# Pacing of the indirect row gathers on the gpsimd queue, in the edge phase and in the layers' low-step path

A Trainium2 kernel in raw Bass, reviewed for correctness before it was run.

## The reference

~~~python
import numpy as np
import jax
import jax.numpy as jnp
def _softmax(x, axis=-1):
    return jax.nn.softmax(x, axis=axis)
def _gelu(x):
    return jax.nn.gelu(x, approximate=True)
def _silu(x):
    return jax.nn.silu(x)
def _sigmoid(x):
    return jax.nn.sigmoid(x)
def _layernorm(x, axis=-1, eps=1e-05):
    m = jnp.mean(x, axis=axis, keepdims=True)
    v = jnp.var(x, axis=axis, keepdims=True)
    return (x - m) / jnp.sqrt(v + eps)
def _scatter_add(tgt, idx, src, axis=0):
    return tgt.at[idx].add(src)
def _segment_sum(src, seg, n):
    return jax.ops.segment_sum(src, seg, n)
kernel_name = 'mk_gnn_resnorm_d4_gnn_r8_a3efae'
def setup_inputs(seed: int=0):
    np.random.seed(seed)
    _w = jnp.asarray
    def _rec_inputs():
        import jax
        import jax.numpy as jnp
        _gk = jax.random.key(seed)
        x = -0.000202 + 1 * jax.random.normal(jax.random.fold_in(_gk, 1), (6250, 128), jnp.float32)
        _s = jax.random.randint(jax.random.fold_in(_gk, 2), (50000,), 0, 6250, jnp.int32)
        _d = jax.random.randint(jax.random.fold_in(_gk, 3), (50000,), 0, 6250, jnp.int32)
        _loop = jnp.arange(6250, dtype=jnp.int32)
        src = jnp.concatenate([_s, _d, _loop])
        dst = jnp.concatenate([_d, _s, _loop])
        _o = jnp.argsort(dst, stable=True)
        src = src[_o]
        dst = dst[_o]
        edge_attr_64 = 0.000167468 + 1.0002 * jax.random.normal(jax.random.fold_in(_gk, 11), (106250, 64), jnp.float32)
        edge_weight = jax.random.uniform(jax.random.fold_in(_gk, 13), (106250,), jnp.float32, 0.0, 0.999998)
        return (x, src, dst, edge_attr_64, edge_weight)
    x, src, dst, edge_attr_64, edge_weight = _rec_inputs()
    def _L0_gnn_setup():
        import jax, jax.numpy as jnp
        import numpy as np
        N_NODES = 6250
        N_EDGES = 80000
        NODE_DIM = 128
        EDGE_DIM = 64
        HIDDEN_DIM = 128
        key = jax.random.key(seed)
        ks = jax.random.split(key, 12)
        x = jax.random.normal(ks[0], (N_NODES, NODE_DIM), dtype=jnp.float32)
        edge_index = jax.random.randint(ks[1], (2, N_EDGES), 0, N_NODES, dtype=jnp.int64)
        edge_attr = jax.random.normal(ks[2], (N_EDGES, EDGE_DIM), dtype=jnp.float32)
        fan1 = NODE_DIM + EDGE_DIM
        W1 = jax.random.normal(ks[3], (HIDDEN_DIM, fan1), dtype=jnp.float32) / np.sqrt(fan1)
        b1 = jnp.zeros((HIDDEN_DIM,), dtype=jnp.float32)
        W2 = jax.random.normal(ks[4], (HIDDEN_DIM, HIDDEN_DIM), dtype=jnp.float32) / np.sqrt(HIDDEN_DIM)
        b2 = jnp.zeros((HIDDEN_DIM,), dtype=jnp.float32)
        Wih = jax.random.normal(ks[5], (3 * NODE_DIM, HIDDEN_DIM), dtype=jnp.float32) / np.sqrt(HIDDEN_DIM)
        bih = jnp.zeros((3 * NODE_DIM,), dtype=jnp.float32)
        Whh = jax.random.normal(ks[6], (3 * NODE_DIM, NODE_DIM), dtype=jnp.float32) / np.sqrt(NODE_DIM)
        bhh = jnp.zeros((3 * NODE_DIM,), dtype=jnp.float32)
        return {'x': x, 'edge_index': edge_index, 'edge_attr': edge_attr, 'W1': W1, 'b1': b1, 'W2': W2, 'b2': b2, 'Wih': Wih, 'bih': bih, 'Whh': Whh, 'bhh': bhh}
    _L0_gnn_all = _L0_gnn_setup()
    _L0_gnn_in = {k: v for k, v in _L0_gnn_all.items() if k in ('W1', 'b1', 'W2', 'b2', 'Wih', 'bih', 'Whh', 'bhh')}
    del _L0_gnn_all
    def _L1_gnn_setup():
        import jax, jax.numpy as jnp
        import numpy as np
        def _augment_edges(edge_index, num_nodes):
            src0, dst0 = (edge_index[0], edge_index[1])
            loop = jnp.arange(num_nodes, dtype=edge_index.dtype)
            src = jnp.concatenate([src0, dst0, loop])
            dst = jnp.concatenate([dst0, src0, loop])
            return (src, dst)
        key = jax.random.key(seed)
        k1, k2, k3 = jax.random.split(key, 3)
        N, E, D_IN, D_OUT = (12500, 125000, 128, 128)
        x = jax.random.normal(k1, (N, D_IN), dtype=jnp.float32)
        edge_index = jax.random.randint(k2, (2, E), 0, N, dtype=jnp.int64)
        W = jax.random.normal(k3, (D_OUT, D_IN), dtype=jnp.float32) * (1.0 / np.sqrt(D_IN))
        bias = jnp.zeros((D_OUT,), dtype=jnp.float32)
        return {'x': x, 'edge_index': edge_index, 'W': W, 'bias': bias, 'num_nodes': N}
    _L1_gnn_all = _L1_gnn_setup()
    _L1_gnn_in = {k: v for k, v in _L1_gnn_all.items() if k in ('W', 'bias')}
    del _L1_gnn_all
    def _L2_gnn_setup():
        import jax, jax.numpy as jnp
        import numpy as np
        N = 6250
        E = 100000
        D_IN = 128
        D_OUT = 128
        key = jax.random.key(seed)
        k1, k2, k3 = jax.random.split(key, 3)
        seq = jax.random.normal(k1, (N, D_IN), dtype=jnp.float32)
        edge_index = jax.random.randint(k2, (2, E), 0, N, dtype=jnp.int32)
        W = jax.random.normal(k3, (D_IN, D_OUT), dtype=jnp.float32) * (1.0 / np.sqrt(D_IN))
        b = jnp.zeros((D_OUT,), dtype=jnp.float32)
        prelu_w = jnp.full((1,), 0.25, dtype=jnp.float32)
        return {'seq': seq, 'edge_index': edge_index, 'W': W, 'b': b, 'prelu_w': prelu_w}
    _L2_gnn_all = _L2_gnn_setup()
    _L2_gnn_in = {k: v for k, v in _L2_gnn_all.items() if k in ('W', 'b', 'prelu_w')}
    del _L2_gnn_all
    def _L3_gnn_setup():
        import jax, jax.numpy as jnp
        import numpy as np
        N_NODES = 6250
        N_EDGES = 100000
        IN_C, HID, OUT_C = (128, 256, 128)
        def _gcn_norm(edge_index, edge_weight, n_nodes):
            loop = jnp.arange(n_nodes, dtype=edge_index.dtype)
            src = jnp.concatenate([edge_index[0], loop])
            dst = jnp.concatenate([edge_index[1], loop])
            w = jnp.concatenate([edge_weight, jnp.ones((n_nodes,), edge_weight.dtype)])
            deg = jax.ops.segment_sum(w, dst, num_segments=n_nodes)
            dinv = jnp.where(deg > 0, deg ** (-0.5), 0.0)
            norm = dinv[src] * w * dinv[dst]
            return (src, dst, norm)
        def _gcn_conv(x, W, b, src, dst, norm, n_nodes):
            m = x @ W
            msg = m[src] * norm[:, None]
            out = jax.ops.segment_sum(msg, dst, num_segments=n_nodes)
            return out + b
        key = jax.random.key(seed)
        ks = jax.random.split(key, 10)
        x = jax.random.normal(ks[0], (N_NODES, IN_C), dtype=jnp.float32)
        edge_index = jax.random.randint(ks[1], (2, N_EDGES), 0, N_NODES, dtype=jnp.int64)
        edge_weight = jax.random.uniform(ks[2], (N_EDGES,), dtype=jnp.float32)
        def glorot(k, fan_in, fan_out):
            lim = (6.0 / (fan_in + fan_out)) ** 0.5
            return jax.random.uniform(k, (fan_in, fan_out), minval=-lim, maxval=lim, dtype=jnp.float32)
        W1 = glorot(ks[3], IN_C, HID)
        b1 = jnp.zeros((HID,), jnp.float32)
        W2 = glorot(ks[4], HID, HID)
        b2 = jnp.zeros((HID,), jnp.float32)
        W3 = glorot(ks[5], HID, OUT_C)
        b3 = jnp.zeros((OUT_C,), jnp.float32)
        return {'x': x, 'edge_index': edge_index, 'edge_weight': edge_weight, 'W1': W1, 'b1': b1, 'W2': W2, 'b2': b2, 'W3': W3, 'b3': b3}
    _L3_gnn_all = _L3_gnn_setup()
    _L3_gnn_in = {k: v for k, v in _L3_gnn_all.items() if k in ('W1', 'b1', 'W2', 'b2', 'W3', 'b3')}
    del _L3_gnn_all
    return {'x': x, 'src': src, 'dst': dst, 'edge_attr_64': edge_attr_64, 'edge_weight': edge_weight, 'L0_gnn_W1': _L0_gnn_in['W1'], 'L0_gnn_b1': _L0_gnn_in['b1'], 'L0_gnn_W2': _L0_gnn_in['W2'], 'L0_gnn_b2': _L0_gnn_in['b2'], 'L0_gnn_Wih': _L0_gnn_in['Wih'], 'L0_gnn_bih': _L0_gnn_in['bih'], 'L0_gnn_Whh': _L0_gnn_in['Whh'], 'L0_gnn_bhh': _L0_gnn_in['bhh'], 'L1_gnn_W': _L1_gnn_in['W'], 'L1_gnn_bias': _L1_gnn_in['bias'], 'L2_gnn_W': _L2_gnn_in['W'], 'L2_gnn_b': _L2_gnn_in['b'], 'L2_gnn_prelu_w': _L2_gnn_in['prelu_w'], 'L3_gnn_W1': _L3_gnn_in['W1'], 'L3_gnn_b1': _L3_gnn_in['b1'], 'L3_gnn_W2': _L3_gnn_in['W2'], 'L3_gnn_b2': _L3_gnn_in['b2'], 'L3_gnn_W3': _L3_gnn_in['W3'], 'L3_gnn_b3': _L3_gnn_in['b3']}
def reference(x, src, dst, edge_attr_64, edge_weight, L0_gnn_W1, L0_gnn_b1, L0_gnn_W2, L0_gnn_b2, L0_gnn_Wih, L0_gnn_bih, L0_gnn_Whh, L0_gnn_bhh, L1_gnn_W, L1_gnn_bias, L2_gnn_W, L2_gnn_b, L2_gnn_prelu_w, L3_gnn_W1, L3_gnn_b1, L3_gnn_W2, L3_gnn_b2, L3_gnn_W3, L3_gnn_b3):
    import jax
    import jax.numpy as jnp
    def _L0_gnn_ref(x, edge_index, edge_attr, W1, b1, W2, b2, Wih, bih, Whh, bhh):
        import jax, jax.numpy as jnp
        import numpy as np
        N_NODES = 6250
        N_EDGES = 80000
        NODE_DIM = 128
        EDGE_DIM = 64
        HIDDEN_DIM = 128
        src, dst = (edge_index[0], edge_index[1])
        msg_in = jnp.concatenate([x[src], edge_attr], axis=-1)
        h = jax.nn.relu(msg_in @ W1.T + b1)
        messages = h @ W2.T + b2
        agg = jax.ops.segment_sum(messages, dst, num_segments=x.shape[0])
        gi = agg @ Wih.T + bih
        gh = x @ Whh.T + bhh
        i_r, i_z, i_n = jnp.split(gi, 3, axis=-1)
        h_r, h_z, h_n = jnp.split(gh, 3, axis=-1)
        r = jax.nn.sigmoid(i_r + h_r)
        z = jax.nn.sigmoid(i_z + h_z)
        n = jnp.tanh(i_n + r * h_n)
        return (1.0 - z) * n + z * x
    def _L1_gnn_ref(x, edge_index, W, bias, num_nodes):
        import jax, jax.numpy as jnp
        import numpy as np
        def _augment_edges(edge_index, num_nodes):
            src0, dst0 = (edge_index[0], edge_index[1])
            loop = jnp.arange(num_nodes, dtype=edge_index.dtype)
            src = jnp.concatenate([src0, dst0, loop])
            dst = jnp.concatenate([dst0, src0, loop])
            return (src, dst)
        src, dst = _augment_edges(edge_index, num_nodes)
        ones = jnp.ones(dst.shape[0], dtype=x.dtype)
        deg = jax.ops.segment_sum(ones, dst, num_segments=num_nodes)
        dis = jnp.where(deg > 0, jax.lax.rsqrt(jnp.maximum(deg, 1.0)), 0.0)
        norm = dis[src] * dis[dst]
        messages = x[src] * norm[:, None]
        agg = jax.ops.segment_sum(messages, dst, num_segments=num_nodes)
        out = agg @ W.T + bias
        return jax.nn.relu(out)
    def _L2_gnn_ref(seq, edge_index, W, b, prelu_w):
        import jax, jax.numpy as jnp
        import numpy as np
        N = 6250
        E = 100000
        D_IN = 128
        D_OUT = 128
        n = seq.shape[0]
        xW = seq @ W
        loop = jnp.arange(n, dtype=edge_index.dtype)
        row = jnp.concatenate([edge_index[0], loop])
        col = jnp.concatenate([edge_index[1], loop])
        deg = jax.ops.segment_sum(jnp.ones_like(col, dtype=xW.dtype), col, num_segments=n)
        dinv = jnp.where(deg > 0, jax.lax.rsqrt(deg), 0.0)
        norm = dinv[row] * dinv[col]
        msg = xW[row] * norm[:, None]
        out = jax.ops.segment_sum(msg, col, num_segments=n)
        out = out + b
        return jnp.where(out > 0, out, prelu_w[0] * out)
    def _L3_gnn_ref(x, edge_index, edge_weight, W1, b1, W2, b2, W3, b3):
        import jax, jax.numpy as jnp
        import numpy as np
        N_NODES = 6250
        N_EDGES = 100000
        IN_C, HID, OUT_C = (128, 256, 128)
        def _gcn_norm(edge_index, edge_weight, n_nodes):
            loop = jnp.arange(n_nodes, dtype=edge_index.dtype)
            src = jnp.concatenate([edge_index[0], loop])
            dst = jnp.concatenate([edge_index[1], loop])
            w = jnp.concatenate([edge_weight, jnp.ones((n_nodes,), edge_weight.dtype)])
            deg = jax.ops.segment_sum(w, dst, num_segments=n_nodes)
            dinv = jnp.where(deg > 0, deg ** (-0.5), 0.0)
            norm = dinv[src] * w * dinv[dst]
            return (src, dst, norm)
        def _gcn_conv(x, W, b, src, dst, norm, n_nodes):
            m = x @ W
            msg = m[src] * norm[:, None]
            out = jax.ops.segment_sum(msg, dst, num_segments=n_nodes)
            return out + b
        n = x.shape[0]
        src, dst, norm = _gcn_norm(edge_index, edge_weight, n)
        h = jax.nn.relu(_gcn_conv(x, W1, b1, src, dst, norm, n))
        h = jax.nn.relu(_gcn_conv(h, W2, b2, src, dst, norm, n))
        return _gcn_conv(h, W3, b3, src, dst, norm, n)
    edge_index = jnp.stack([src, dst])
    x = _layernorm(x + _L0_gnn_ref(x, edge_index, edge_attr_64, L0_gnn_W1, L0_gnn_b1, L0_gnn_W2, L0_gnn_b2, L0_gnn_Wih, L0_gnn_bih, L0_gnn_Whh, L0_gnn_bhh), axis=-1)
    x = _layernorm(x + _L1_gnn_ref(x, edge_index, L1_gnn_W, L1_gnn_bias, 6250), axis=-1)
    x = _layernorm(x + _L2_gnn_ref(x, edge_index, L2_gnn_W, L2_gnn_b, L2_gnn_prelu_w), axis=-1)
    x = _layernorm(x + _L3_gnn_ref(x, edge_index, edge_weight, L3_gnn_W1, L3_gnn_b1, L3_gnn_W2, L3_gnn_b2, L3_gnn_W3, L3_gnn_b3), axis=-1)
    return x
_drawn_inputs = setup_inputs
def setup_inputs(seed=0):
    import zlib
    import numpy as np
    out = dict(_drawn_inputs(seed))
    spreads = {'L0_gnn_b1': (0.0, 0.1),
     'L0_gnn_b2': (0.0, 0.1),
     'L0_gnn_bih': (0.0, 0.521),
     'L0_gnn_bhh': (0.0, 0.708),
     'L1_gnn_bias': (0.0, 0.1),
     'L2_gnn_b': (0.0, 0.1),
     'L3_gnn_b1': (0.0, 0.1),
     'L3_gnn_b2': (0.0, 0.1),
     'L3_gnn_b3': (0.0, 0.1)}
    factors = {'edge_weight': 3.372}
    for name, (base, spread) in spreads.items():
        noise = np.random.default_rng([zlib.crc32(name.encode()), seed]).standard_normal(out[name].shape)
        drawn = base * np.exp(spread * noise) if base else spread * noise
        out[name] = jnp.asarray(drawn.astype(out[name].dtype))
    for name, factor in factors.items():
        out[name] = (out[name] * factor).astype(out[name].dtype)
    return out
~~~

## The kernel before

This version passed the check below.

Parts that the change does not touch are left out, as marked.

~~~python
from contextlib import ExitStack
import concourse.bass as bass
from concourse import mybir
P = 128
N = 6250
E = 106250
FD = 128
ED = 64
HID = 256
NB = (N + P - 1) // P
NP = NB * P
TS = 16
STEPS = -(-E // (P * TS))
T = STEPS * TS
TR = -(-T // P) * P
TH = 4
W = 64
HS = T // TH
RING = 8
PAD_NODE = N
CB = 7
CHUNKS = NB // CB
EPS = 1e-5
VT = 20
NK = (NB + 1) // 2
NV = 5
SUBS = -(-NK // 2)
HALF = 7
SORT_AT = 4
STAGES = 3
GB = 4
GROUPS = -(-NB // GB)
CHK = 7
CHKS = NB // CHK
LOWS = (16, 24)
LAP = 4 * GB * P
PER_GROUP = 17
EARLY_BY, LATE_BY = 1, 18
FAR = 1e6
# ... lines 40 to 44 left out
ALU = mybir.AluOpType
ACT = mybir.ActivationFunctionType
AX = mybir.AxisListType
# ... lines 48 to 50 left out
class Chain:
    def __init__(self, eng, sem):
        self.eng, self.sem, self.n = eng, sem, 0
    def step(self, ins):
        self.n += 1
        ins.then_inc(self.sem, 1)
        self.eng.wait_ge(self.sem, self.n)
def wait_apart(eng, sem, value, passed):
    eng.wait_ge(sem, value)
    eng.sem_inc(passed, 1)
def taken_by(eng, sem, value):
    eng.wait_ge(sem, value)
    eng.sem_clear(sem)
def taken_gathered(pool, sem, value):
    pool.wait_ge(sem, value)
    pool.dma_reset(range(sem.num, sem.num + 1))
    pool.sem_clear(sem)
def per_row(col, n):
    return col.unsqueeze(2).to_broadcast([col.shape[0], col.shape[1], n])
# ... lines 70 to 74 left out
def build(nc, a, out):
    with ExitStack() as ctx:
        def sb(name, shape, dt=F32, c=ctx):
            return c.enter_context(nc.sbuf_tensor(name, shape, dt))
        def ps(name, shape, c):
            return c.enter_context(nc.psum_tensor(name, shape, F32))
        phase_sems = []
        def sem(name):
            phase_sems.append(nc.alloc_semaphore(name=name))
# ... lines 84 to 89 left out
        p_table = nc.dram_tensor("p_table", [NP, FD], F32).ap()
        tables = [nc.dram_tensor(f"x_table{i}", [NP, 3 * FD], BF16).ap() for i in range(2)]
        tables += [nc.dram_tensor("x_table2", [NP, FD], F32).ap()]
        h_table = nc.dram_tensor("h_table", [NP, HID], F32).ap()
        m_table = nc.dram_tensor("m_table", [NP, FD], F32).ap()
        counts_fwd = nc.dram_tensor("counts_fwd", [NB, P, NP], BF16).ap()
        counts_rev = nc.dram_tensor("counts_rev", [NB, P, NP], BF16).ap()
        weights_fwd = nc.dram_tensor("weights_fwd", [NB, P, NP], F32).ap()
        left_rec = nc.dram_tensor("left_rec", [P, T, 8], F32).ap()
        left_sum = nc.dram_tensor("left_sum", [P, 2, NP], F32).ap()
# ... lines 100 to 124 left out
        l3b1, l3b2 = (biases[:, 3 * FD + i * HID:3 * FD + (i + 1) * HID] for i in range(2))
        prelu = biases[:, 3 * FD + 2 * HID:3 * FD + 2 * HID + 1]
        x = sb("x", [P, NB, FD])
        rows_a = sb("rows_a", [P, 3 * NP // 2])
# ... lines 129 to 151 left out
        with ExitStack() as c:
# ... lines 153 to 162 left out
            with ExitStack() as c0:
# ... lines 164 to 204 left out
                XQ = 4
                xt_in = [sem(f"xt_in{q}") for q in range(XQ)]
                PG = [(j, min(4, NB - j)) for j in range(0, NB, 4)]
                x_cut = [min(NB, 4 * -(-len(PG) * q // XQ)) * P for q in range(XQ + 1)]
                p_cut = [0, 4, 7, 10, len(PG)]
                with nc.Block() as block:
# ... lines 211 to 238 left out
                    @block.gpsimd
                    def _(pool):
                        nc.gpsimd.iota(iota_i[:], [[1, 2 * P]], base=0, channel_multiplier=0).then_inc(iotas, 1)
                        nc.gpsimd.iota(row_i[:], [[1, 1]], base=0, channel_multiplier=1).then_inc(iotas, 1)
                        nc.gpsimd.memset(acc[:], 0.0).then_inc(cleared, 1)
                        nc.gpsimd.memset(placed[:], 0.0).then_inc(cleared, 1)
                        nc.gpsimd.memset(deg_left[:], 0.0).then_inc(cleared, 1)
                        pool.wait_ge(cleared, 3)
                    @block.scalar
                    def _(act):
# ... lines 249 to 264 left out
                    def _(dve):
                        chain = Chain(dve, a_dve)
                        V = nc.vector
# ... lines 268 to 404 left out
            hot_w = arena[:, 4 * P * HALF:16 * P * HALF].rearrange("p (h v k c) -> p h v k c", h=2, v=3, c=P)
            ring = x_room[:, 0:RING * TH * FD].rearrange("p (q e) -> p q e", q=RING)
            msg = x_room[:, RING * TH * FD:(RING + 4) * TH * FD].rearrange("p (q e) -> p q e", q=4)
            edge = rows_a[0:ED + 1, 8 * P * HALF:8 * P * HALF + 4 * TH * P].rearrange("p (h e) -> p h e", h=2)
            hot = sb("hot", [P, 4, TH, W], F32, c)
# ... lines 410 to 424 left out
            hots_ready, filled, evicted = sem("hots_ready"), sem("filled"), sem("evicted")
            gathered = [sem(f"gathered{q}") for q in range(RING)]
            edge_in = [sem(f"edge_in{h}") for h in range(2)]
            edge_mul, pre_done, msg_done, passed = sem("edge_mul"), sem("pre_done"), sem("msg_done"), sem("passed")
            hot_ready, step_sum, added = sem("hot_ready"), sem("step_sum"), sem("added")
            staged_out = [sem(f"staged_out{q}") for q in range(STAGES)]
            rec_copied, rec_moved, nodes_in, xt_ahead = sem("rec_copied"), sem("rec_moved"), sem("nodes_in"), sem("xt_ahead")
            count_ready, counted = sem("count_ready"), sem("counted")
            UN = NB * SUBS
            NARROW = LOWS[0]
# ... lines 435 to 448 left out
            EVENTS = HS + 4
# ... lines 450 to 463 left out
            with nc.Block() as block:
                @block.vector
                def _(dve):
                    chain = Chain(dve, b_dve)
                    V = nc.vector
# ... lines 469 to 532 left out
                    def message_sum(j):
                        if j >= 4:
                            dve.wait_ge(step_sum, j // 2 - 1)
                        V.tensor_tensor(hot[:, j % 4], per_block(iota_row[:, 0:W], TH),
                                        per_row(local0[:, j * TH:(j + 1) * TH], W), ALU.is_equal).then_inc(hot_ready, 1)
                        dve.wait_ge(gathered[j % RING], 16 * TH * (j // RING + 1))
                        dve.wait_ge(edge_mul, j + 1)
                        V.tensor_tensor(msg[:, j % 4], pm[:, j % 2], ring[:, j % RING], ALU.add).then_inc(pre_done, 1)
                    def add_sums(i):
                        ats = [dve.value_load(first_i[0:1, 2 * i + h:2 * i + h + 1], min_val=0, max_val=NP) for h in range(2)]
# ... lines 543 to 609 left out
                def _(pe):
# ... lines 611 to 693 left out
                        e = at_place.get(place(u, s))
                        if e is not None:
                            if e < HS:
                                edge_part(e)
                            if e >= 4 and e % 2 == 0:
                                sum_part((e - 4) // 2)
                    DEG = 64 + 4 * NB
                    nc.tensor.matmul(ps_deg[:, 0:DEG], zero[:, 0:P], zero[:, 0:DEG], start=True, stop=False)
                    ranks(0)
                    sort(0)
                    ranks(1)
                    for u in range(NB):
                        for s in range(HALF):
                            if s == SORT_AT and u + 1 < NB:
                                sort(u + 1)
                            blocks(u * SUBS + s)
                            first_layer(u, s)
                        for s in range(HALF, SUBS):
                            blocks(u * SUBS + s)
                            if s == HALF + 2 and u + 2 < NB:
                                ranks(u + 2)
                            first_layer(u, s)
                    nc.tensor.matmul(ps_deg[:, 0:DEG], zero[:, 0:P], zero[:, 0:DEG], start=False, stop=True).then_inc(filled, 1)
                    pe.wait_ge(count_ready, 1)
                    nc.tensor.matmul(ps_sort[:, 0:4], ones[:], total[:, 0:4], start=True, stop=True).then_inc(counted, 1)
                @block.scalar
                def _(act):
                    for n in range(UN):
                        (u, s), q = divmod(n, SUBS), n % STAGES
                        w = sub_cols(s)
                        if n >= STAGES:
                            act.wait_ge(staged_out[q], 16 * sum(stores(i) for i in range(q, n, STAGES)))
                        for j, k in enumerate(sub_pairs(s)):
                            f = fill_of(u, s, j)
                            if u < NARROW:
                                break
                            act.wait_ge(filled, f + 1)
                            n_col = min(2 * P, NP - k * 2 * P)
                            nc.scalar.copy(st_cnt[:, q, :, j * 2 * P:j * 2 * P + n_col], ps_mat[:, f % 3, :].rearrange(
                                "p (d c) -> p d c", d=2)[:, :, 0:n_col]).then_inc(evicted, 1)
                        f = fill_of(u, s, 2)
                        act.wait_ge(filled, f + 1)
                        to = st_cnt[:, q, 1, 0:w] if u < NARROW else st_wt[:, q, 0:w]
                        nc.scalar.copy(to, ps_mat[:, f % 3, 0:w]).then_inc(evicted, 1)
                        if place(u, s) is not None:
                            e = behind(place(u, s), 4, 6)
                            if e is not None and e < HS:
                                act.wait_ge(pre_done, e + 1)
                                nc.scalar.activation(msg[:, e % 4], msg[:, e % 4], ACT.Relu).then_inc(msg_done, 1)
                    act.wait_ge(filled, fills_before(NB) + 1)
                    nc.scalar.copy(rec[:, :, 7], weight[:]).then_inc(rec_copied, 1)
                    act.wait_ge(rec_copied, 1)
                @block.gpsimd
                def _(pool):
                    for j in range(HS):
                        if j >= RING:
                            wait_apart(pool, pre_done, j - RING + 1, passed)
                        for t in range(TH):
                            pool.indirect_dma_start(
                                ring[:, j % RING, t * FD:(t + 1) * FD], None, p_table,
                                bass.IndirectOffsetOnAxis(src_i[:, j * TH + t:j * TH + t + 1].bitcast(U32), 0)
                            ).then_inc(gathered[j % RING], 16)
                    pool.wait_ge(filled, fills_before(NB) + 1)
                    nc.gpsimd.tensor_copy(rec[:, :, 0].bitcast(I32), src_i[:]).then_inc(rec_moved, 1)
                    nc.gpsimd.tensor_copy(rec[:, :, 1].bitcast(I32), dst_i[:]).then_inc(rec_moved, 1)
                    pool.wait_ge(rec_moved, 2)
                @block.sync
                def _(sp):
                    def edges(i):
                        if i >= 2:
                            sp.wait_ge(edge_mul, 2 * i - 2)
                        sp.dma_start(edge[:, i % 2, :], a["edge_feat"][:, i * 2 * TH * P:(i + 1) * 2 * TH * P]
                                     ).then_inc(edge_in[i % 2], 16)
                    edges(0)
                    edges(1)
                    for n in range(UN):
                        (u, s), q = divmod(n, SUBS), n % STAGES
                        cols = slice(s * 4 * P, s * 4 * P + sub_cols(s))
                        sp.wait_ge(evicted, fill_of(u, s, 2) + 1)
                        sp.dma_start(counts_rev[u, :, cols], st_cnt[:, q, 1, 0:sub_cols(s)]).then_inc(staged_out[q], 16)
                        if u >= NARROW:
                            sp.dma_start(counts_fwd[u, :, cols], st_cnt[:, q, 0, 0:sub_cols(s)]).then_inc(staged_out[q], 16)
                            sp.dma_start(weights_fwd[u, :, cols], st_wt[:, q, 0:sub_cols(s)]).then_inc(staged_out[q], 16)
                        e = at_place.get(place(u, s))
                        if e is not None and e >= 2 and e % 2 == 0 and e // 2 + 1 < HS // 2:
                            edges(e // 2 + 1)
                    for q in range(STAGES):
                        sp.wait_ge(staged_out[q], 16 * sum(stores(i) for i in range(q, UN, STAGES)))
                    sp.wait_ge(added, HS // 2)
                    sp.dma_start(x[:], a["x_nodes"]).then_inc(nodes_in, 16)
                    sp.wait_ge(edge_mul, HS)
                    sp.wait_ge(filled, fills_before(NB) + 1)
                    for h in range(2):
                        sp.dma_start(xt_early[h], a["x_feat"][:, h * CB * P:(h + 1) * CB * P]).then_inc(xt_ahead, 16)
                    sp.wait_ge(nodes_in, 16)
                    sp.wait_ge(xt_ahead, 32)
            clear_sems()
            with ExitStack() as c2:
                rec_t = sb("rec_t", [P, 8], F32, c2)
                near = sb("near", [P, 3], F32, c2)
                done_hot = hot_s[:].rearrange("p h j c -> p (h j c)").bitcast(F32)
                hot2 = done_hot[:, 0:3 * P].rearrange("p (q c) -> p q c", q=3)
                edge1, row1 = done_hot[0:ED + 1, 3 * P:4 * P], done_hot[:, 4 * P:4 * P + FD]
                rest_in, rest_go, rest_rows, rest_edge = sem("rest_in"), sem("rest_go"), sem("rest_rows"), sem("rest_edge")
                rest_hot, rest_mul, rest_msg, rest_used = sem("rest_hot"), sem("rest_mul"), sem("rest_msg"), sem("rest_used")
                rest_near, rest_got = sem("rest_near"), sem("rest_got")
                rest_round, rest_read, d_dve = sem("rest_round"), sem("rest_read"), sem("d_dve")
                root_in, root_out, passed2 = sem("root_in"), sem("root_out"), sem("passed2")
                def rest_loop(eng, a_tile, at_start, at_end):
                    rounds = eng.value_load(left_i[0:1, 1:2], min_val=1, max_val=NB)
                    tiles = eng.value_load(left_i[0:1, 3:4], min_val=1, max_val=T)
# ... lines 805 to 811 left out
                with nc.Block() as block:
# ... lines 813 to 819 left out
                    @block.gpsimd
                    def _(pool):
                        def a_tile(v, t):
                            taken_by(pool, rest_go, 1)
                            pool.sem_inc(passed2, 1)
                            pool.indirect_dma_start(row1, None, p_table,
                                                    bass.IndirectOffsetOnAxis(rec_t[:, 0:1].bitcast(U32), 0)
                                                    ).then_inc(rest_rows, 16)
                            taken_gathered(pool, rest_rows, 16)
                            pool.sem_inc(rest_got, 1)
                        rest_loop(pool, a_tile, nothing, nothing)
                    @block.tensor
                    def _(pe):
# ... lines 833 to 856 left out
                    def _(dve):
                        chain = Chain(dve, d_dve)
                        V = nc.vector
# ... lines 860 to 908 left out
        with ExitStack() as c:
# ... lines 910 to 921 left out
            with nc.Block() as block:
# ... lines 923 to 978 left out
                def _(dve):
                    chain = Chain(dve, d_dve)
                    V = nc.vector
# ... lines 982 to 1029 left out
        def layer(name, kind, K, Fo, given, mats, self_n, dis_in, bias, dis_out, wts, table, table_out, made, stored, slots,
                  lows, spare):
            both = len(mats) == 2
            exact = kind not in ("relu", "prelu")
            weighted = exact
            stats = [given] if exact else [given[:, q] for q in range(3)]
            MDT = F32 if exact else BF16
            two = kind == "hidden2"
            wide = K * P
            RDT, row_n = (F32, wide) if exact else (BF16, 3 * P)
# ... lines 1040 to 1051 left out
            FIRST, LATER = 1, (3, 5)
            weights = [min(GB, NB - g * GB) if p else 0 for p, g in enumerate(products) for _ in range(CHKS)]
            usable = sum(weights) - (0 if kind == "prelu" else CHKS - LATER[0] + 1) * weights[-1]
            beside = [[] for _ in weights]
            so_far = 0
# ... lines 1057 to 1076 left out
            TASKS = len(tasks)
            ENDS = starts[-1] + 5
# ... lines 1079 to 1082 left out
            FINISH = 1 if kind in ("hidden", "hidden2") else 2
            RL = 3 if two else 4
            HL = 2 if two else 4
            pas = 1 if two else 3
            with ExitStack() as c:
                mat = sb(f"mat_{name}", [P, slots, GB, CHK, P], MDT, c)
                REVS = 3
# ... lines 1090 to 1095 left out
                own = None if exact else sb(f"own_{name}", [P, 2, GB, P], F32, c)
                ys = 1 if kind in ("hidden", "hidden2") else 2
                y2 = sb(f"y_{name}", [P, ys, GB, Fo], F32, c)
                t1 = None if kind in ("hidden", "hidden2") else sb(f"t1_{name}", [P, GB, Fo], F32, c)
                small = sb(f"small_{name}", [P, 4, GB], F32, c)
                y_t = sb(f"yt_{name}", [P, 2, GB * P], F32, c) if two else None
                acc = sb(f"acc_{name}", [P, K, span + W], F32, c)
                room = spare[:, 0:RL * TH * wide] if exact else spare[:, 0:RL * TH * row_n // 2].bitcast(BF16)
                ring = room.rearrange("p (q t f) -> p q t f", q=RL, t=TH)
                hot = sb(f"hot_{name}", [P, HL, TH, W], BF16, c)
                split = sb(f"split_{name}", [P, 2, 3, TH, wide], BF16, c) if exact else None
# ... lines 1107 to 1116 left out
                po = ps(f"po_{name}", [P, 2, K, 512], c)
                pcs = 1 if exact and kind != "last" else 2
                pc = ps(f"pc_{name}", [P, pcs, Fo * GB], c)
                pw = ps(f"pw_{name}", [P, 512], c) if two else None
# ... lines 1121 to 1132 left out
                rows_out = [sem(f"rows_out_{name}{q}") for q in range(2)]
                gathered = [sem(f"gathered_{name}{q}") for q in range(RL)]
                hot_ready, step_sum, added = sem(f"hot_ready_{name}"), sem(f"step_sum_{name}"), sem(f"added_{name}")
                rest_in, rest_rows, rest_near, rest_hot = (sem(f"rest_in_{name}"), sem(f"rest_rows_{name}"),
# ... lines 1137 to 1139 left out
                rest_go, rest_got, rest_keep, rest_free = (sem(f"rest_go_{name}"), sem(f"rest_got_{name}"),
                                                           sem(f"rest_keep_{name}"), sem(f"rest_free_{name}"))
                passed = sem(f"passed_{name}")
                high_ready, high_off = sem(f"high_ready_{name}"), sem(f"high_off_{name}")
                mid_ready, planes_ready = sem(f"mid_ready_{name}"), sem(f"planes_ready_{name}")
                near_at = 4 if both else 5 + lows
                EARLY = 2 if exact else CHKS + 1
                assert exact or sum(len(js) for js in beside[:EARLY - 1]) <= RL
                def blocks_in(g):
                    return min(GB, NB - g * GB)
                def nodes_of(g):
                    return slice(g * GB, g * GB + blocks_in(g))
                def is_low(g):
                    return g * GB < low_n
                def rest_counts(eng):
                    rounds = eng.value_load(left_i[0:1, 0:1], min_val=1, max_val=NB)
                    tiles = eng.value_load(left_i[0:1, 2:3], min_val=1, max_val=T)
                    return rounds, tiles
                def at_task(n):
                    return [(f, n - at) for f, at in enumerate(starts) if 0 <= n - at < 5]
                def steps_at(n):
                    return beside[n] if n < len(beside) else []
                with nc.Block() as block:
                    @block.sync
                    def _(sp):
                        for p, g in enumerate(products):
                            nb = blocks_in(g)
                            for ch in range(CHKS):
                                n = p * CHKS + ch
                                if has_fwd[p]:
                                    m = fwd_before[n]
                                    q = m % slots
                                    if m >= slots:
                                        sp.wait_ge(chunk_used, fwd_chunks[m - slots] + 1)
                                    sp.dma_start(mat[:, q, 0:nb].rearrange("p d s c -> p d (s c)"),
                                                 mats[0][g * GB:g * GB + nb, :, ch * CHK * P:(ch + 1) * CHK * P].rearrange(
                                                     "d p m -> p d m")).then_inc(mat_in[q], 16)
                                if both:
                                    if n >= REVS:
                                        if has_fwd[(n - REVS) // CHKS]:
                                            sp.wait_ge(chunk_ready, fwd_before[n - REVS] + 1)
                                        else:
                                            sp.wait_ge(chunk_used, n - REVS + 1)
                                    sp.dma_start(rev[:, n % REVS, :, 0:nb * P],
                                                 mats[1][ch * CHK:(ch + 1) * CHK, :, g * GB * P:(g * GB + nb) * P].rearrange(
                                                     "s p m -> p s m")).then_inc(rev_in[n % REVS], 16)
                    @block.gpsimd
                    def _(pool):
                        def rest():
                            rounds, tiles = rest_counts(pool)
                            def a_round(v):
                                def a_tile(t):
                                    taken_by(pool, rest_go, 1)
                                    pool.sem_inc(passed, 1)
                                    for q in range(kinds):
                                        at = kinds - 1 - q
                                        pool.indirect_dma_start(
                                            row2[:, q, :], None, table,
                                            bass.IndirectOffsetOnAxis(rec_t[:, at:at + 1].bitcast(U32), 0)
                                        ).then_inc(rest_rows, 16)
                                    taken_gathered(pool, rest_rows, 16 * kinds)
                                    pool.sem_inc(rest_got, 1)
                                reg_loop(pool, tiles, a_tile)
                            reg_loop(pool, rounds, a_round)
                        def rows_of_step(j):
                            if j >= RL:
                                wait_apart(pool, planes_ready if exact else step_sum, j - RL + 1, passed)
                            for t in range(TH):
                                pool.indirect_dma_start(
                                    ring[:, j % RL, t, :], None, table,
                                    bass.IndirectOffsetOnAxis(low_src[:, j * TH + t:j * TH + t + 1].bitcast(U32), 0)
                                ).then_inc(gathered[j % RL], 16)
                        ahead = 0 if exact else RL
                        for j in range(ahead):
                            rows_of_step(j)
                        rest()
                        for j in range(ahead, low_js):
                            rows_of_step(j)
                    @block.tensor
                    def _(pe):
                        free_at_first(pe, rest_used)
                        def rest():
                            rounds, tiles = rest_counts(pe)
                            def a_round(v):
                                def a_tile(t):
                                    taken_by(pe, rest_got, 1)
                                    taken_by(pe, rest_hot, kinds)
                                    for q in range(kinds):
                                        for k in range(row_n // P):
                                            o = k if exact else 0
                                            mm = nc.tensor.matmul(pl[:, o * P:(o + 1) * P], row2[:, q, k * P:(k + 1) * P],
                                                                  hot2[:, q, :], start=False, stop=False)
                                    mm.then_inc(rest_used, 1)
                                taken_by(pe, rest_read, 1)
                                nc.tensor.matmul(pl[:, 0:wide], zero[:, 0:P], zero[:, 0:wide], start=True, stop=False)
                                reg_loop(pe, tiles, a_tile)
                                nc.tensor.matmul(pl[:, 0:wide], zero[:, 0:P], zero[:, 0:wide], start=False,
                                                 stop=True).then_inc(rest_round, 1)
                            reg_loop(pe, rounds, a_round)
                            taken_by(pe, rest_read, 1)
                        def half_step(j):
                            pe.wait_ge(hot_ready, j + 1)
                            if exact:
                                pe.wait_ge(planes_ready, j + 1)
                            else:
                                pe.wait_ge(gathered[j % RL], 16 * TH * (j // RL + 1))
                            if j >= pas:
                                pe.wait_ge(added, j - pas + 1)
                            for k in range(K):
                                for t in range(TH):
                                    for v in range(3):
                                        rows = split[:, j % 2, v, t, k * P:(k + 1) * P] if exact else ring[:, j % RL, t, v * P:(v + 1) * P]
                                        mm = nc.tensor.matmul(pa[:, j % pas, k * W:(k + 1) * W], rows, hot[:, j % HL, t, :],
                                                              start=(t == 0 and v == 0), stop=(t == TH - 1 and v == 2))
                            mm.then_inc(step_sum, 1)
                        def chunk(n):
                            p, ch = divmod(n, CHKS)
                            g = products[p]
                            steps = steps_at(n)
                            after = [((i + 1) * CHK) // (len(steps) + 1) for i in range(len(steps))]
                            nb = blocks_in(g)
                            m = fwd_before[n]
                            if not has_fwd[p]:
                                pe.wait_ge(rev_in[n % REVS], 16 * (n // REVS + 1))
                            elif both:
                                pe.wait_ge(chunk_ready, m + 1)
                            else:
                                pe.wait_ge(mat_in[m % slots], 16 * (m // slots + 1))
# ... lines 1268 to 1298 left out
                        def conv(f):
# ... lines 1300 to 1304 left out
                            for d in range(blocks_in(tasks[f])):
                                o = pc[:, f % pcs, d * Fo:(d + 1) * Fo]
                                if kind == "last":
                                    mm = nc.tensor.transpose(o, sums[:, f % once, 0, d * P:(d + 1) * P], ident[:])
                                else:
# ... lines 1310 to 1348 left out
                    def _(act):
# ... lines 1350 to 1369 left out
                        def high(j):
                            act.wait_ge(gathered[j % RL], 16 * TH * (j // RL + 1))
                            if j >= 2:
                                act.wait_ge(step_sum, j - 1)
                            for t in range(TH):
                                part = nc.scalar.activation(split[:, j % 2, 0, t, :], ring[:, j % RL, t, :], ACT.Copy,
                                                            scale=low_weight[:, j * TH + t:j * TH + t + 1])
                            part.then_inc(high_ready, 1)
                        def mid(j):
                            act.wait_ge(high_off, j + 1)
                            nc.scalar.copy(split[:, j % 2, 1], ring[:, j % RL]).then_inc(mid_ready, 1)
                        def store(f):
                            g = tasks[f]
                            nb, js = blocks_in(g), nodes_of(g)
                            act.wait_ge(rows_ready, f + 1)
                            if kind == "last":
                                if nb * P + g * GB * P <= N:
                                    act.dma_start(out[g * GB * P:(g * GB + nb) * P, :].rearrange("(b p) f -> p b f", p=P),
# ... lines 1388 to 1399 left out
                        for n in range(ENDS):
# ... lines 1401 to 1405 left out
                            for f, piece in at_task(n):
# ... lines 1407 to 1409 left out
                                if two and piece == 1:
# ... lines 1411 to 1415 left out
                                    cp.then_inc(turned_read, 1)
                                if kind in ("relu", "prelu", "last") and piece == 2:
                                    act.wait_ge(act_in, 2 * f + 1)
                                    nc.scalar.activation(t1[:, 0:nb, 0:FD], y2[:, f % ys, 0:nb], ACT.Square).then_inc(act_out, 1)
                                if kind in ("relu", "prelu", "last") and piece == 3:
                                    act.wait_ge(act_in, 2 * f + 2)
                                    nc.scalar.activation(small[:, 2, 0:nb], small[:, 1, 0:nb], ACT.Sqrt).then_inc(act_out, 1)
# ... lines 1423 to 1427 left out
                    def _(dve):
                        chain = Chain(dve, d_dve)
                        V = nc.vector
# ... lines 1431 to 1459 left out
                        def off_high(j):
                            dve.wait_ge(high_ready, j + 1)
                            for t in range(TH):
                                row = ring[:, j % RL, t, :]
                                part = V.scalar_tensor_tensor(out=row, in0=row, scalar=low_weight[:, j * TH + t:j * TH + t + 1],
                                                              in1=split[:, j % 2, 0, t, :], op0=ALU.mult, op1=ALU.subtract)
                            part.then_inc(high_off, 1)
                        def last_plane(j):
                            dve.wait_ge(mid_ready, j + 1)
                            V.tensor_tensor(split[:, j % 2, 2], ring[:, j % RL], split[:, j % 2, 1],
                                            ALU.subtract).then_inc(planes_ready, 1)
                        def add_sums(j):
# ... lines 1472 to 1516 left out
                        def finish(f):
                            nb, js = blocks_in(tasks[f]), nodes_of(tasks[f])
                            xc = x[:, js, :]
                            y = y2[:, f % ys, 0:nb]
                            if f and kind == "hidden":
                                dve.wait_ge(rows_ready, f)
                            dve.wait_ge(conv_done, f + 1)
# ... lines 1524 to 1526 left out
                            chain.step(V.tensor_tensor(y, y, per_block(bias, nb), ALU.add))
                            if kind == "hidden":
                                chain.step(V.tensor_scalar(y, y, 0.0, None, ALU.max))
                                V.tensor_tensor(made[:, js, :], y, per_row(dis_out[:, js], Fo), ALU.mult).then_inc(rows_ready, 1)
# ... lines 1531 to 1534 left out
                            t = t1[:, 0:nb]
                            if kind == "relu":
                                chain.step(V.tensor_scalar(y, y, 0.0, None, ALU.max))
                            if kind == "prelu":
                                chain.step(V.tensor_scalar(t, y, 0.0, prelu, ALU.min, ALU.mult))
                                chain.step(V.scalar_tensor_tensor(out=y, in0=y, scalar=0.0, in1=t, op0=ALU.max, op1=ALU.add))
                            chain.step(V.tensor_tensor(y, y, xc, ALU.add))
# ... lines 1542 to 1545 left out
                        def finish_norm(f):
# ... lines 1547 to 1554 left out
                            norm = V.tensor_tensor(xc, y, per_row(s_inv, FD), ALU.mult)
                            if kind == "last":
                                norm.then_inc(rows_ready, 1)
                                return
                            chain.step(norm)
                            if kind == "prelu":
                                V.tensor_tensor(made[:, js, :], xc, per_row(dis_out[:, js], FD), ALU.mult).then_inc(rows_ready, 1)
                                return
# ... lines 1563 to 1581 left out
                        for n in range(ENDS):
# ... lines 1583 to 1603 left out
                            for f, piece in at_task(n):
                                if piece == FINISH:
                                    finish(f)
                                if two and piece == 2:
                                    finish_wide(f)
                                if piece == 3 and kind in ("relu", "prelu", "last"):
                                    finish_norm(f)
            clear_sems()
# ... lines 1612 to 1614 left out
        layer("l1", "relu", 1, FD, planes_of(rows_a), (counts_fwd, counts_rev), self1, dis1, l1b, dis2, [l1w[:]],
              tables[0], tables[1], planes_of(rows_b), triples_of(rows_b), 3, 0, spare_b)
        layer("l2", "prelu", 1, FD, planes_of(rows_b), (counts_fwd,), self2, dis2, l2b, dis3, [l2w[:]],
              tables[1], tables[2], rows_of(rows_a, FD), rows_of(rows_a, FD), 3, 0, spare_b)
        layer("l3a", "hidden", 1, HID, rows_of(rows_a, FD), (weights_fwd,), self3, dis3, l3b1, dis3, [l3w1[:]],
# ... lines 1620 to 1624 left out
def kernel(**inputs):
# ... lines 1626 to 1664 left out
    for name, v in arrays.items():
        v = np.ascontiguousarray(v)
        given[f"in_{name}"] = v
        aps[name] = nc.dram_tensor(f"in_{name}", v.shape, mybir.dt.from_np(v.dtype), kind="ExternalInput").ap()
    out = nc.dram_tensor("out", (N, FD), F32, kind="ExternalOutput").ap()
# ... lines 1670 to 1673 left out
~~~

## The change

The change limits how many indirect gathers the gpsimd queue has outstanding. Before the gathers of step `j` are issued, the pool engine waits until all but one of the `TH` gathers of step `j - 1` have completed, so at most one old gather overlaps the new step's. The wait goes through `wait_apart`, so it stands as its own instruction. The edge phase and every layer kind except `prelu` use it, selected by `spaced`.

~~~diff
--- before.py
+++ after.py
@@ -745,8 +745,10 @@
                     act.wait_ge(rec_copied, 1)
                 @block.gpsimd
                 def _(pool):
                     for j in range(HS):
+                        if j:
+                            wait_apart(pool, gathered[(j - 1) % RING], 16 * (TH * ((j - 1) // RING) + TH - 1), passed)
                         if j >= RING:
                             wait_apart(pool, pre_done, j - RING + 1, passed)
                         for t in range(TH):
                             pool.indirect_dma_start(
@@ -1201,15 +1203,18 @@
                                     pool.sem_inc(rest_got, 1)
                                 reg_loop(pool, tiles, a_tile)
                             reg_loop(pool, rounds, a_round)
                         def rows_of_step(j):
+                            if j and spaced:
+                                wait_apart(pool, gathered[(j - 1) % RL], 16 * (TH * ((j - 1) // RL) + TH - 1), passed)
                             if j >= RL:
                                 wait_apart(pool, planes_ready if exact else step_sum, j - RL + 1, passed)
                             for t in range(TH):
                                 pool.indirect_dma_start(
                                     ring[:, j % RL, t, :], None, table,
                                     bass.IndirectOffsetOnAxis(low_src[:, j * TH + t:j * TH + t + 1].bitcast(U32), 0)
                                 ).then_inc(gathered[j % RL], 16)
+                        spaced = kind != "prelu"
                         ahead = 0 if exact else RL
                         for j in range(ahead):
                             rows_of_step(j)
                         rest()
~~~

## The check

The check is the build for the chip, then a run in the instruction-level simulator with its race detector on. The run must end, and the outputs must be finite and agree with the reference within bounds. The ways it can end:

A. it passes
B. a data race: two accesses to the same memory (SBUF, PSUM or DRAM) that nothing orders, a PSUM bank conflict among them
C. a semaphore race: a wait that different increments can meet, or an increment or clear that is not ordered with a wait and can change what the wait sees
D. deadlock or hang: instructions wait on each other for ever, whether the build finds the cycle, the simulator stops, or the run times out
E. NaN or inf turns up in an output or on the way
F. wrong values: finite, but they differ from the reference by more than the check allows
G. a read of memory that was never written or still holds another tile's data, or an access out of bounds
H. the build refuses the kernel: no space, an operand or instruction that the hardware rules do not allow, or a check of the builder such as low-precision accumulation
I. the chip stops the program with an error

## The review, before the run

**What is new.** Two waits are added on the pool engine. Both have the form `wait_apart(pool, gathered[(j - 1) % RING], 16 * (TH * ((j - 1) // RING) + TH - 1), passed)`, with `RL` for `RING` in the layers. No instruction, buffer or address moves. The data orderings of the passing version all remain.

**Values, edge phase.** T = 52 · 16 = 832 and HS = 208. With TH = 4 and RING = 8, step j = 1 waits for `gathered[0]` ≥ 48. At that point four gathers were issued on that semaphore, so it ends at 64. At j = 9 the wait is for 16 · (4 + 3) = 112, and the semaphore ends at 128. The earlier lap has fully landed by then. Step 8 was issued only after `pre_done` ≥ 1, and DVE raises that after `dve.wait_ge(gathered[j % RING], 16 * TH * (j // RING + 1))`. The threshold is therefore always reachable and is always three of the current four gathers.

**Deadlock.** The awaited gathers are already issued and need nothing further from the pool. The following `pre_done`, `planes_ready` or `step_sum` wait is unchanged. In `relu`, the four early steps wait only on their own gathers before `rest()`. In the exact kinds, `rest()` runs first and step 0 skips the new wait. No cycle appears.

**Buffers.** `ring` slots are still reused only after the consumer's count. Consumers still wait for full multiples of 16 · TH: DVE in `message_sum`, PE in `half_step` and ACT in `high`. No reader trusts the partial count, so no data race or stale read follows from it.

**`passed`.** It is incremented only by the pool and is never waited on in the shown lines. In the edge phase it grows from 200 to 407, which is harmless.

**Python.** `spaced` is assigned after `rows_of_step` is defined but before its first call, so the closure resolves. `kind`, `RL` and `gathered` are in scope.

**Numerics, shapes, space.** These are unchanged.

**The doubtful place: the wait at TH − 1.** The four gathers of a step all end in `.then_inc(gathered[j % RING], 16)` on one semaphore, and nothing waits between them. All four can be in flight when the pool waits for 48. The Trainium skill's DMA page ("DMA: Bandwidth & Descriptors") says that DMAs on one queue are not ordered in completion. It also says that when DMAs in flight share a semaphore, a later DMA's partial increments can fill an earlier one's count.

So 48 can be reached by gathers 0, 1, 2, or by 0, 1, 3, or by a mix of per-engine increments from all four. The fourth increment of 16 is unordered with the wait. As pacing this is harmless, but a detector that asks which increments met a wait has no single answer.

Every other DMA wait visible in the kernel avoids this. `gathered`, `staged_out`, `edge_in`, `mat_in` and `rev_in` have one semaphore per slot, and the waits shown on them are for full counts. `nodes_in`, `xt_ahead` and `rest_rows` are also awaited in full. The new waits are the only visible ones that stop partway through a group of DMAs sharing a semaphore.

The first exposure is in the edge phase at j = 1, `gathered[0]` ≥ 48. The layers repeat it for every kind but `prelu`.

**What would save it.** If the detector treats DMAs issued on one gpsimd queue as completing in issue order, 48 means exactly the first three gathers and the version passes. No shown line settles that. Waiting for all TH gathers, or giving the awaited gather its own semaphore, would remove the question.

**Least trust:** the threshold `TH - 1` in both `wait_apart` lines.

Chances: A 33%, B 3%, C 57%, D 3%, E 0.5%, F 1%, G 0.5%, H 1.5%, I 0.5%.

Forecast: C

## The result

The version failed with a semaphore race.

~~~text
SemaphoreRace: Pool (I-32436) waits for semaphore $140 gathered0 >= 48, which can be met by Pool (I-32425) (incremented it to 16), Pool (I-32428) (incremented it to 32), Pool (I-32431) (incremented it to 48) and also by Pool (I-32428) (incremented it to 32), Pool (I-32431) (incremented it to 48), Pool (I-32434) (incremented it to 64): on hardware the wait may pass after either.
~~~

## The repair

A later version passed the same check. Against the failing version:

~~~diff
--- before.py
+++ after.py
@@ -740,27 +740,27 @@
                             if e is not None and e < HS:
                                 act.wait_ge(pre_done, e + 1)
                                 nc.scalar.activation(msg[:, e % 4], msg[:, e % 4], ACT.Relu).then_inc(msg_done, 1)
                     act.wait_ge(filled, fills_before(NB) + 1)
                     nc.scalar.copy(rec[:, :, 7], weight[:]).then_inc(rec_copied, 1)
                     act.wait_ge(rec_copied, 1)
                 @block.gpsimd
                 def _(pool):
                     for j in range(HS):
-                        if j:
-                            wait_apart(pool, gathered[(j - 1) % RING], 16 * (TH * ((j - 1) // RING) + TH - 1), passed)
                         if j >= RING:
                             wait_apart(pool, pre_done, j - RING + 1, passed)
                         for t in range(TH):
                             pool.indirect_dma_start(
                                 ring[:, j % RING, t * FD:(t + 1) * FD], None, p_table,
                                 bass.IndirectOffsetOnAxis(src_i[:, j * TH + t:j * TH + t + 1].bitcast(U32), 0)
                             ).then_inc(gathered[j % RING], 16)
+                            if j and t == 0:
+                                wait_apart(pool, gathered[(j - 1) % RING], 16 * TH * ((j - 1) // RING + 1), passed)
                     pool.wait_ge(filled, fills_before(NB) + 1)
                     nc.gpsimd.tensor_copy(rec[:, :, 0].bitcast(I32), src_i[:]).then_inc(rec_moved, 1)
                     nc.gpsimd.tensor_copy(rec[:, :, 1].bitcast(I32), dst_i[:]).then_inc(rec_moved, 1)
                     pool.wait_ge(rec_moved, 2)
                 @block.sync
                 def _(sp):
                     def edges(i):
                         if i >= 2:
                             sp.wait_ge(edge_mul, 2 * i - 2)
@@ -1198,27 +1198,27 @@
                                         pool.indirect_dma_start(
                                             row2[:, q, :], None, table,
                                             bass.IndirectOffsetOnAxis(rec_t[:, at:at + 1].bitcast(U32), 0)
                                         ).then_inc(rest_rows, 16)
                                     taken_gathered(pool, rest_rows, 16 * kinds)
                                     pool.sem_inc(rest_got, 1)
                                 reg_loop(pool, tiles, a_tile)
                             reg_loop(pool, rounds, a_round)
                         def rows_of_step(j):
-                            if j and spaced:
-                                wait_apart(pool, gathered[(j - 1) % RL], 16 * (TH * ((j - 1) // RL) + TH - 1), passed)
                             if j >= RL:
                                 wait_apart(pool, planes_ready if exact else step_sum, j - RL + 1, passed)
                             for t in range(TH):
                                 pool.indirect_dma_start(
                                     ring[:, j % RL, t, :], None, table,
                                     bass.IndirectOffsetOnAxis(low_src[:, j * TH + t:j * TH + t + 1].bitcast(U32), 0)
                                 ).then_inc(gathered[j % RL], 16)
+                                if j and t == 0 and spaced:
+                                    wait_apart(pool, gathered[(j - 1) % RL], 16 * TH * ((j - 1) // RL + 1), passed)
                         spaced = kind != "prelu"
                         ahead = 0 if exact else RL
                         for j in range(ahead):
                             rows_of_step(j)
                         rest()
                         for j in range(ahead, low_js):
                             rows_of_step(j)
                     @block.tensor
                     def _(pe):
~~~

## Which parts matter

Each of these was run through the same check:

- the repair without its part at lines 758 to 758 (from `pool.wait_ge(filled, fills_before(NB) + 1)`) of the failing version: passed the check
- the repair without its part at lines 1216 to 1216 (from `spaced = kind != "prelu"`) of the failing version: passed the check
- only the part of the repair at lines 749 to 750 (from `if j:`) of the failing version: failed with a semaphore race ("SemaphoreRace: Pool (I-39174) waits for semaphore $125 gathered_l10 >= 48, which can be met by Pool (I-39163) (incremented it to 16), Pool (I-39166) (incremented it to 32), Pool (I-39169) (incremented it to 48) and also by Pool (I-39166) (incremented it to 32), Pool (I-39169) (incremented it to 48), Pool (I-39172) (incremented it to 64): on hardware the wait may pass after either.")
- the repair without its part at lines 1207 to 1208 (from `if j and spaced:`) of the failing version: failed with a semaphore race ("SemaphoreRace: Pool (I-39588) waits for semaphore $125 gathered_l10 >= 48, which can be met by Pool (I-39577) (incremented it to 16), Pool (I-39580) (incremented it to 32), Pool (I-39583) (incremented it to 48) and also by Pool (I-39580) (incremented it to 32), Pool (I-39583) (incremented it to 48), Pool (I-39586) (incremented it to 64): on hardware the wait may pass after either.")
- only the part of the repair at lines 758 to 758 (from `pool.wait_ge(filled, fills_before(NB) + 1)`) of the failing version: failed with a semaphore race, as before
- only the part of the repair at lines 1207 to 1208 (from `if j and spaced:`) of the failing version: failed with a semaphore race, as before

## Why

The fault is the threshold in the two added `wait_apart` lines. In the edge phase it is `16 * (TH * ((j - 1) // RING) + TH - 1)`, and in `rows_of_step` it is the same expression with `RL`.

At j = 1 in the edge phase the line waits on `gathered[0]` for 16 · (4 · 0 + 3) = 48. Before it, step 0 has issued four gathers in a row. Each ends in `.then_inc(gathered[j % RING], 16)` and no wait stands between them. The semaphore will therefore reach 64, and the wait asks for three quarters of that.

Nothing orders the completions of the four. The tool names the two extreme sets. I-32425, I-32428 and I-32431 reach 48 when the fourth gather is last. I-32428, I-32431 and I-32434 reach 48 when the first gather is last. A wait that two different sets of increments can meet is a semaphore race. The value 48 on `gathered0` occurs only for j - 1 = 0, so the trip is j = 1.

The layer line has the same arithmetic. For `l1`, `RL` is 4, and the second trip waits for `gathered_l10` ≥ 48 while four gathers can be in flight on that semaphore.

The two deletions remove the fault, and both are needed:
- With only the edge wait deleted, the check fails on `gathered_l10 >= 48`.
- With the whole repair except the layer deletion, it fails on the same semaphore.
- With only the layer deletion, it fails as before, in the edge phase.

The two inserted waits do not decide the check. The repair without the edge insertion passed, and so did the repair without the layer insertion. With both left out, the code is the version before the change, which passed, apart from an unused `spaced`. That pair of deletions alone was not run as such.

The insertions restore the pacing in a sound form. After the first gather of step j, the pool waits for `16 * TH * ((j - 1) // RING + 1)` on the previous step's semaphore. That is every increment issued on it so far. The next gathers on that slot come from the same pool engine, after this wait. Only one set can meet the wait.

The limit on outstanding gathers also survives. Among the steps' gathers, counted whole and taken to finish in issue order, the failing version meant at most one old and four new, which is five. The repaired code can hold four of one step and the first of the next, again five. This is a cure of the wait, not a way to hide it.

The evidence does not settle two things. No run names the waits in the layers after `l1`, although the same line serves each kind with `spaced` true. No run shows what pacing does to the kernel's time.

## On a chip

Wrong values are unlikely on a chip. The DMA page of the Trainium skill says that DMAs on one queue are not ordered in completion and that those sharing a semaphore can fill each other's count, so the wait may pass with any of the four gathers unfinished; but the consumers' waits shown on these semaphores are for the full `16 * TH * (...)`, so by the code only the pacing is looser than written. Whether looser pacing does any other harm is not shown.

## The review in hindsight

The review was right, and the step that decided it was the count at `TH - 1`. It noted that four gathers share one semaphore with no wait between them, that the wait asks for 48 of 64, and that the fourth increment is therefore unordered with the wait. It also named the first exposure, j = 1 on `gathered[0]`, which is the wait in the tool's message.

Checking the other visible DMA waits helped. All of them ask for full counts, so the new ones stood out. The review separated this from a data race by pointing out that the consumers' visible waits on these semaphores are still for the full count.

Its first suggested remedy, waiting for all `TH` gathers, is the threshold that the repair uses. The repair also moves the wait behind the first gather of the new step, which keeps some overlap.

There is no real flaw. The remaining doubt, whether the detector counts gathers of one gpsimd queue as completing in order, is answered by the message: it lets the fourth finish before the first.

## What to carry to other kernels

When a wait is added on a semaphore that several DMAs increment, compare its threshold with the total issued on that semaphore by then. If it is less than the total and nothing orders the DMAs, different sets of increments can meet it, even when all come from one queue. Wait for the full count, and get overlap by placing the wait after some work that does not depend on it and that increments another semaphore. When one faulty pattern appears in two places, repair both: here each run's message named only one of them.
